# A change to a kernel

A Trainium2 kernel in raw Bass. Each change is traced through the code before it is run; then its result is given, and at the end why.

## The inputs

The reference program's inputs, by name, type and shape:

~~~text
x: float32 [16, 256, 256]
cond_256: float32 [16, 64]
cond_64: float32 [16, 64]
mask_SxS_bk1: bool [256, 256]
L0_cond_input_basis: float32 [64, 256]
L0_cond_mode_to_rank: float32 [64, 64]
L0_cond_output_basis: float32 [64, 256]
L1_cond_Wq: float32 [256, 256]
L1_cond_Wk: float32 [256, 256]
L1_cond_Wv: float32 [256, 256]
L1_cond_Wo: float32 [256, 256]
L1_cond_g1w: float32 [256, 64]
L1_cond_g1b: float32 [256]
L1_cond_b1w: float32 [256, 64]
L1_cond_b1b: float32 [256]
L1_cond_g2w: float32 [256, 64]
L1_cond_g2b: float32 [256]
L1_cond_b2w: float32 [256, 64]
L1_cond_b2b: float32 [256]
L1_cond_gate_w: float32 [1024, 256]
L1_cond_hid_w: float32 [1024, 256]
L1_cond_out_w: float32 [256, 1024]
L2_cond_Wqkv: float32 [768, 256]
L2_cond_bqkv: float32 [768]
L2_cond_Wout: float32 [256, 256]
L2_cond_bout: float32 [256]
L2_cond_Wc1: float32 [256, 320]
L2_cond_bc1: float32 [256]
L2_cond_Wc2: float32 [16, 256]
L2_cond_bc2: float32 [16]
L2_cond_We1: float32 [256, 64]
L2_cond_be1: float32 [256]
L2_cond_We2: float32 [256, 256]
L2_cond_be2: float32 [256]
L2_cond_ln_g: float32 [256]
L2_cond_ln_b: float32 [256]
L3_cond_Wq: float32 [256, 256]
L3_cond_Wk: float32 [256, 256]
L3_cond_Wv: float32 [256, 256]
L3_cond_Wo: float32 [256, 256]
L3_cond_rms_scale: float32 [256]
L3_cond_Wc: float32 [512, 64]
L3_cond_bc: float32 [512]
~~~

## The kernel

This version passes the check below. Parts that the changes do not touch are left out, as marked.

~~~python
from contextlib import ExitStack
import numpy as np
import concourse.bass as bass
from concourse import mybir
F32 = mybir.dt.float32
F32R = mybir.dt.float32r
BF16 = mybir.dt.bfloat16
ALU = mybir.AluOpType
ACT = mybir.ActivationFunctionType
AX = mybir.AxisListType.X
P = 128
NBATCH, S, D = 16, 256, 256
H, HD = 16, 16
TC, DC = S // P, D // P
C = 64
CA = C + 1
FF = 1024
FC = FF // P
HG = 4
NG = H // HG
HW = 32
PBUF = 8
LAYERS = (1, 2, 3)
FI = 0.3 * 0.7
BIG = -1e30
SHIFT = 96
SCORE_ROWS, SHIFTED_ROWS = SHIFT, SHIFT + 2
G1, B1, G2, B2, C1, SPEC, RANK, FIELD, SILU = 0, 2, 4, 6, 8, 10, 11, 12, 14
NV = 15
class Event:
    def __init__(self, sem, per):
        self.sem, self.per = sem, per
    def at(self, b, k):
        return b * self.per + k
class Ring:
    def __init__(self, sem, banks, readers):
        self.banks, self.readers, self.uses = banks, readers, list(readers)
        self.full = Event(sem, len(readers))
    def bank(self, use):
        return self.banks[self.uses.index(use) % len(self.banks)]
    def wait_filled(self, eng, b, use):
        eng.wait_ge(self.full.sem, self.full.at(b, self.uses.index(use) + 1))
        return self.bank(use)
    def wait_free(self, pe, b, use):
        u, n = self.uses.index(use), len(self.banks)
        if u >= n:
            event, k = self.readers[self.uses[u - n]]
            pe.wait_ge(event.sem, event.at(b, k))
        else:
            event, _ = self.readers[self.uses[u::n][-1]]
            pe.wait_ge(event.sem, event.at(b, 0))
        return self.bank(use)
def order_of(layer):
    out = []
    def add(side, what, first=0, end=None):
        out.extend((side, what, n) for n in range(first, first + 1 if end is None else end))
    maxima_here = 13 if layer == 1 else 12
    between = {2: ("cond",), 6: ("xn",), 8: ("xT",)} if layer == 1 else {1: ("stage",), 6: ("xT",)}
    add("back", "vectors")
    for h in range(H):
        add("back", "probs", h)
        for what in between.get(h, ()):
            add("head", what)
        if h >= H - maxima_here:
            add("middle", "smax", h - (H - maxima_here))
        if h % HG == 1 and h > HG:
            add("back", "pv", h // HG - 1)
    add("back", "pv", NG - 1)
    if layer == 1:
        add("back", "tok")
        add("head", "q")
        add("back", "oT")
        add("head", "k")
        add("back", "wo")
        add("head", "split")
        add("middle", "smax", maxima_here, H - 1)
        add("head", "v")
        add("back", "yn")
        add("middle", "smax", H - 1)
        add("back", "yT")
        add("next", "load")
        add("next", "spec")
        add("middle", "max")
        add("next", "rank")
        add("back", "ffn", 0, FC)
        add("back", "down")
    else:
        add("middle", "smax", maxima_here, H)
        if layer == 2:
            add("back", "sumv")
        add("back", "tok")
        add("middle", "max")
        add("head", "q")
        add("head", "k")
        add("head", "split")
        add("back", "oT")
        add("head", "v")
        if layer == 2:
            add("head", "coh1")
        add("back", "wo")
        if layer == 2:
            add("head", "coh2")
        else:
            add("back", "mod")
        add("next", "load")
    return out
def cond_resid_kernel(nc, ins, out):
    with ExitStack() as ctx:
        def sb(name, shape, dt=F32):
            return ctx.enter_context(nc.sbuf_tensor(name, shape, dt))
        def sem(name):
            return ctx.enter_context(nc.semaphore(name))
        banks = [ctx.enter_context(nc.psum_tensor(f"bank{i}", [P, 512], F32)) for i in range(8)]
        o_bank = banks[6:8]
        probs = sb("probs", [P, PBUF, TC, S])
        probs_flat = probs[:, :, :, :].rearrange("p h t s -> p (h t s)")
        class Carver:
            def __init__(self, flat):
                self.flat, self.at = flat, 0
            def __call__(self, shape):
                size = int(np.prod(shape[1:]))
                piece = self.flat[0:shape[0], self.at:self.at + size]
                self.at += size
                if len(shape) == 2:
                    return piece
                names = [f"d{i}" for i in range(len(shape) - 1)]
                return piece.rearrange(f"p ({' '.join(names)}) -> p {' '.join(names)}", **dict(zip(names, shape[1:])))
        setup, ffn = Carver(probs_flat), Carver(probs_flat)
        ot_raw = sb("ot_raw", [P, NG, S])
        setup_more = Carver(ot_raw[:, :, :].rearrange("p g s -> p (g s)"))
        ident = sb("ident", [P, P])
        ident_bf = sb("ident_bf", [P, P], BF16)
        below = setup([C, C])
        ones = sb("ones", [P, P])
        raw, raw_t = setup([C, C]), setup([C, C])
        cond_a = sb("cond_a", [CA, NBATCH])
        cond_w = setup([CA, 10, P])
        we1 = setup([CA, D])
        we2 = setup([P, DC, D])
        be2 = setup([1, D])
        ln_gb = setup([NBATCH, 2, D])
        pe_t = setup([P, DC, S])
        w_basis = sb("w_basis", [P, DC, C])
        w_outb = sb("w_outb", [C, D])
        w_gate, w_hid = sb("w_gate", [P, DC, FF]), sb("w_hid", [P, DC, FF])
        wqkvo = {1: sb("wqkvo1", [P, 4, DC, D])}
        for n, over in ((2, w_gate), (3, w_hid)):
            wqkvo[n] = over[:, :, :].rearrange("p a (b d) -> p (a b) d", d=D).rearrange("p (m c) d -> p m c d", c=DC)
        w_down = sb("w_down", [P, FC, D])
        w_c1 = sb("w_c1", [P, DC, D])
        w_c2 = sb("w_c2", [P, DC, H])
        bqk = sb("bqk", [P, 4])
        bv_rows, bout_rows = sb("bv_rows", [P, D]), sb("bout_rows", [P, D])
        bc2_rows = sb("bc2_rows", [P, H])
        w_mod = sb("w_mod", [CA, 2 * D])
        rms_rows = sb("rms_rows", [P, D])
        mask_q, mask_k = sb("mask_q", [P, TC, S], mybir.dt.uint8), sb("mask_k", [P, TC, S], mybir.dt.uint8)
        big_q, big_k = sb("big_q", [P, TC, S], BF16), sb("big_k", [P, TC, S], BF16)
        some_key = sb("some_key", [P, TC])
        half = sb("half", [P, TC])
        guard = sb("guard", [P, TC])
        xres = sb("xres", [P, NBATCH, TC, D])
        cvec = sb("cvec", [P, NV, NBATCH])
        qs = [sb(f"qs{i}", [P, H, S], F32R) for i in range(2)]
        ks = [sb(f"ks{i}", [P, H, S], F32R) for i in range(2)]
        vp = [sb(f"vp{i}", [P, TC, H, HW]) for i in range(2)]
        coh = [sb(f"coh{i}", [P, TC, H]) for i in range(2)]
        cur_f, cur_b = sb("cur_f", [P, NV]), sb("cur_b", [P, NV])
        x_in, xt_in = sb("x_in", [P, TC, D]), sb("xt_in", [P, DC, S])
        h_spec, h_rank = sb("h_spec", [C, S]), sb("h_rank", [C, S])
        xn = sb("xn", [P, TC, D])
        xt = sb("xt", [P, DC, S])
        qk = sb("qk", [P, 4, S])
        qk_hi, qk_lo = sb("qk_hi", [P, 4, S], F32R), sb("qk_lo", [P, 4, S], F32R)
        rowmax = sb("rowmax", [P, TC, H])
        nm_hi, nm_lo = sb("nm_hi", [H, S], F32R), sb("nm_lo", [H, S], F32R)
        rz = sb("rz", [P, TC, H])
        on = sb("on", [P, TC, D])
        ot = sb("ot", [P, DC, S])
        stat = sb("stat", [P, 3, TC])
        statb = sb("statb", [P, 3, TC])
        y = sb("y", [P, TC, D])
        yn = sb("yn", [P, TC, D])
        yt = sb("yt", [P, DC, S])
        th, act1 = ffn([P, 2, S]), ffn([P, 2, S])
        hm = ffn([P, FC, S])
        c1t = xt_in
        zz, ez = sb("zz", [P, TC, H]), sb("ez", [P, TC, H])
        mod_l = sb("mod_l", [CA, P])
        mod_a, mod_s = x_in[:, 0, :], x_in[:, 1, :]
        gj, gj_row = setup_more([C, 2 * C]), setup_more([C, 2 * C])
        gj_c = setup([C, 4])
        tinv, tinv_t, qmat, sgn = (setup([C, C]) for _ in range(4))
        mtr = sb("mtr", [C, P])
        keys_left = xn
        a1 = setup([P, DC, NBATCH])
        fld = setup_more([NBATCH, 3, D])
        fs = setup([NBATCH, 8])
        fld_t = setup([P, DC, NBATCH])
        th_c = setup([C, NBATCH])
        s_ld0, s_ld = sem("s_ld0"), {n: sem(f"s_ld{n}") for n in LAYERS}
        s_memset = sem("s_memset")
        s_vch, s_pe0, s_act0, s_pool0 = sem("s_vch"), sem("s_pe0"), sem("s_act0"), sem("s_pool0")
        s_gj_row, s_gj_bc, s_gj_up = sem("s_gj_row"), sem("s_gj_bc"), sem("s_gj_up")
        s_setup = sem("s_setup")
        def ev(name, per):
            return Event(sem(name), per)
        x_loaded, h_spec_ok, h_rank_ok, x1_ok = ev("x_loaded", 32), ev("h_spec_ok", 1), ev("h_rank_ok", 1), ev("x1_ok", 1)
        sq1, ms1, inv1, xn_ok = ev("sq1", TC), ev("ms1", 1), ev("inv1", 1), ev("xn_ok", TC)
        y_ok, sq2, ms2, inv2 = ev("y_ok", 1), ev("sq2", TC), ev("ms2", 1), ev("inv2", 1)
        yn_ok, yt_ok, xy_ok = ev("yn_ok", TC), ev("yt_ok", DC), ev("xy_ok", 1)
        th_ok, act1_ok, hm_ok = ev("th_ok", FC), ev("act1_ok", FC), ev("hm_ok", FC)
        c1_ok, zz_ok, ez_ok, coh_ok = ev("c1_ok", DC), ev("zz_ok", 1), ev("ez_ok", 1), ev("coh_ok", 3)
        sumv_ok = ev("sumv_ok", 1)
        rz_coh, on_field, attn2_ok = ev("rz_coh", TC), ev("on_field", TC), ev("attn2_ok", 1)
        rz_some, attn3_ok, sq3, ms3, inv3 = ev("rz_some", TC), ev("attn3_ok", 1), ev("sq3", TC), ev("ms3", 1), ev("inv3", 1)
        mod_l_ok, mod_ok, mod_sum, stored = ev("mod_l_ok", 1), ev("mod_ok", 2), ev("mod_sum", 4), ev("stored", 16)
        class Layer:
            def __init__(self, n):
                self.n = n
                self.cur_f, self.cur_b = ev(f"cur_f{n}", 1), ev(f"cur_b{n}", 1)
                self.staged, self.xt = ev(f"staged{n}", 1), ev(f"xt{n}", DC)
                self.q, self.k, self.vp = ev(f"q{n}", 1), ev(f"k{n}", 1), ev(f"vp{n}", 1)
                self.qk_hi, self.qk_lo, self.stacked = ev(f"qk_hi{n}", 1), ev(f"qk_lo{n}", 1), ev(f"stacked{n}", 16 * 12)
                self.rowmax, self.nm, self.shifted = ev(f"rowmax{n}", H), ev(f"nm{n}", 2), ev(f"shifted{n}", 32)
                self.probs, self.pv, self.o_raw = ev(f"probs{n}", H), ev(f"pv{n}", NG), ev(f"o_raw{n}", 2)
                self.rz, self.on, self.ot, self.x_new = ev(f"rz{n}", TC), ev(f"on{n}", TC), ev(f"ot{n}", 1), ev(f"x_new{n}", 1)
                head = {"spec": (h_spec_ok, 1), "rank": (h_rank_ok, 1), "cond": (x1_ok, 1)} if n == 1 else {}
                head |= {"xT": (self.xt, DC), "q": (self.q, 1), "k": (self.k, 1), "v": (self.vp, 1)}
                if n == 2:
                    head |= {"coh1": (c1_ok, DC), "coh2": (zz_ok, 1)}
                self.head = Ring(sem(f"head_full{n}"), banks[0:2], head)
                middle = {f"s{h}": (self.rowmax, h + 1) for h in range(H)} | {"max": (self.nm, 2)}
                self.middle = Ring(sem(f"middle_full{n}"), banks[2:4], middle)
                back = {f"p{h}": (self.probs, h + 1) for h in range(H)}
                back |= {"tok0": (self.on, 1), "tok1": (self.on, 2), "oT": (self.ot, 1)}
                back |= {"wo": ((y_ok, attn2_ok, attn3_ok)[n - 1], 1)}
                if n == 1:
                    back |= {"yT": (yt_ok, DC)} | {f"ffn{f}": (hm_ok, f + 1) for f in range(FC)} | {"down": (self.x_new, 1)}
                if n == 3:
                    back |= {"mod": (mod_ok, 2)}
                self.back = Ring(sem(f"back_full{n}"), banks[4:6], back)
        lay = {n: Layer(n) for n in LAYERS}
        L3 = lay[3]
        def run_layer(eng, L, step):
            order = order_of(L.n)
            def phase(b, par, *sides):
                for side, what, n in order:
                    if side in sides:
                        ahead = ("back", "middle", "head", "next").index(side)
                        step(what, n, b + ahead, (par + ahead) % 2)
            phase(-3, 1, "next")
            phase(-2, 0, "head", "next")
            phase(-1, 1, "middle", "head", "next")
            phase(0, 0, "back", "middle", "head", "next")
            phase(1, 1, "back", "middle", "head", "next")
            with eng.Fori(1, NBATCH // 2 - 2) as j:
                phase(2 * j, 0, "back", "middle", "head", "next")
                phase(2 * j + 1, 1, "back", "middle", "head", "next")
            phase(NBATCH - 4, 0, "back", "middle", "head", "next")
            phase(NBATCH - 3, 1, "back", "middle", "head")
            phase(NBATCH - 2, 0, "back", "middle")
            phase(NBATCH - 1, 1, "back")
        def layer_gate(eng, n):
            if n == 1:
                eng.wait_ge(s_setup, 1)
            else:
                eng.wait_ge(lay[n - 1].x_new.sem, NBATCH)
            eng.wait_ge(s_ld[n], 16 * len(loads[n]))
        def rows(name, n):
            return ins[name].rearrange("(a d) -> a d", a=1).to_broadcast([n, ins[name].shape[0]])
        loads0 = [(ident, "ident"), (raw, "raw"), (raw_t, "raw_t"), (below, "below"), (cond_a, "cond_a"),
                  (cond_w, "cond_w"), (we1, "we1"), (we2, "we2"), (be2, "be2"), (ln_gb, "ln_gb"), (pe_t, "pe_t"),
                  (w_basis, "w_basis"), (w_outb, "w_outb"), (mask_q, "mask_q"), (mask_k, "mask_k"),
                  (bqk, "bqk")]
        loads = {
            1: [(wqkvo[1], "wqkvo1"), (w_gate, "w_gate"), (w_hid, "w_hid"), (w_down, "w_down")],
            2: [(wqkvo[2], "wqkvo2"), (w_c1, "w_c1"), (w_c2, "w_c2"), (bv_rows, "bv"), (bout_rows, "bout"), (bc2_rows, "bc2")],
            3: [(wqkvo[3], "wqkvo3"), (w_mod, "w_mod"), (rms_rows, "rms")],
        }
        mark = {}
        block = ctx.enter_context(nc.Block())
        @block.vector
        def _(dve):
            count = [0]
            def link(a):
                count[0] += 1
                a.then_inc(s_vch, 1)
                dve.wait_ge(s_vch, count[0])
            dve.wait_ge(s_ld0, 16 * (len(loads0) + 2))
            link(dve.tensor_copy(ident_bf[:], ident[:]))
            link(dve.tensor_scalar(bqk[:, 0:DC], bqk[:, 0:DC], HD ** -0.5, None, ALU.mult))
            link(dve.tensor_scalar(big_q[:], mask_q[:], BIG, None, ALU.mult))
            link(dve.tensor_scalar(big_k[:], mask_k[:], BIG, None, ALU.mult))
            link(dve.tensor_scalar(keys_left[:], mask_q[:], -1.0, 1.0, ALU.mult, ALU.add))
            link(dve.tensor_reduce(some_key[:], keys_left[:], AX, ALU.add))
            link(dve.reciprocal(stat[:, 0, :], some_key[:]))
            link(dve.tensor_tensor(some_key[:], some_key[:], stat[:, 0, :], ALU.mult))
            dve.wait_ge(s_pe0, 1)
            link(dve.tensor_copy(cvec[:, 0:10, :], banks[4][:, 0:10 * NBATCH].rearrange("p (v b) -> p v b", v=10)))
            dve.wait_ge(s_act0, 1)
            link(dve.scalar_tensor_tensor(th_c[:], th_c[:], 1.0, cond_a[0:C, :], ALU.add, ALU.mult))
            dve.wait_ge(s_memset, 5)
            link(dve.tensor_scalar(cvec[0:C, SILU, :], th_c[:], 0.5, None, ALU.mult))
            link(dve.tensor_scalar(a1[:], banks[5][:, 0:DC * NBATCH].rearrange("p (c b) -> p c b", c=DC), 0.0, None, ALU.max))
# ... lines 306 to 365 left out
            for n in LAYERS:
                L = lay[n]
                hd, md, bk = L.head, L.middle, L.back
                def step(what, k, b, par):
                    if what == "load":
                        dve.wait_ge(L.xt.sem, L.xt.at(b, 0))
                        if n == 2:
# ... lines 373 to 390 left out
                    if what == "k":
                        dve.wait_ge(L.qk_lo.sem, L.qk_lo.at(b, 0))
                        bank = hd.wait_filled(dve, b, "k")
                        if n == 2:
                            for c in range(DC):
                                a = dve.tensor_scalar(qk[:, DC + c, :], bank[:, c * S:(c + 1) * S], bqk[:, DC + c:DC + c + 1], None, ALU.add)
                        else:
                            a = dve.tensor_copy(qk[:, DC:2 * DC, :], bank[:, :].rearrange("p (c s) -> p c s", c=DC))
                        a.then_inc(L.k.sem, 1)
                    if what == "split":
                        dve.wait_ge(L.q.sem, L.q.at(b, 1))
                        dve.wait_ge(L.k.sem, L.k.at(b, 1))
                        if not (isinstance(b, int) and b < 2):
                            dve.wait_ge(L.pv.sem, L.pv.at(b - 1, 0))
                        dve.wait_ge(L.stacked.sem, L.stacked.at(b, 0))
                        dve.tensor_copy(qk_hi[:], qk[:]).then_inc(L.qk_hi.sem, 1)
                    if what == "v" and n == 2:
                        if not (isinstance(b, int) and b < 2):
                            dve.wait_ge(L.pv.sem, L.pv.at(b - 1, 0))
                        bank = hd.wait_filled(dve, b, "v")
# ... lines 411 to 414 left out
                    if what == "coh2":
# ... lines 416 to 424 left out
                        dve.tensor_scalar(coh[par][:], coh[par][:], 1.0 - FI, None, ALU.mult).then_inc(coh_ok.sem, 1)
                    if what == "smax":
                        bank = md.wait_filled(dve, b, f"s{k}")
                        dve.tensor_reduce(rowmax[:, :, k:k + 1], bank[:, :].rearrange("p (t s) -> p t s", t=TC), AX, ALU.max)\
                            .then_inc(L.rowmax.sem, 1)
                    if what == "max":
# ... lines 431 to 434 left out
                        dve.scalar_tensor_tensor(nm_lo[:], bank[0:H, 0:S], -1.0, nm_hi[:], ALU.mult, ALU.subtract).then_inc(L.nm.sem, 1)
                    if what == "pv" and k % 2 == 1:
                        dve.wait_ge(L.pv.sem, L.pv.at(b, k + 1))
                        dve.tensor_copy(ot_raw[:, k - 1:k + 1, :], o_bank[k // 2][:, :].rearrange("p (g s) -> p g s", g=2)).then_inc(L.o_raw.sem, 1)
                    if what == "tok":
                        for t in range(TC):
# ... lines 441 to 453 left out
                            if n == 2:
                                dve.wait_ge(L.on.sem, L.on.at(b, t + 1))
                                dve.wait_ge(sumv_ok.sem, sumv_ok.at(b, 1))
                                dve.scalar_tensor_tensor(on[:, t, :], o_bank[0][:, 0:D], cur_b[:, FIELD + t:FIELD + t + 1], on[:, t, :],
                                                         ALU.mult, ALU.add).then_inc(on_field.sem, 1)
                    if what == "wo" and n == 1:
                        bank = bk.wait_filled(dve, b, "wo")
                        dve.wait_ge(xy_ok.sem, xy_ok.at(b, 0))
                        dve.tensor_tensor(y[:], bank[:, :].rearrange("p (t d) -> p t d", t=TC), xres[:, b, :, :], ALU.add).then_inc(y_ok.sem, 1)
                    if what == "wo" and n == 2:
                        bank = bk.wait_filled(dve, b, "wo")
                        dve.tensor_tensor(y[:], bank[:, :].rearrange("p (t d) -> p t d", t=TC),
# ... lines 466 to 500 left out
        def _(sp):
# ... lines 502 to 506 left out
            def load_layer(n):
                for tile, name in loads[n]:
                    src = ins[name]
                    if len(src.shape) == 1:
                        src = rows(name, P)
                    sp.dma_start(tile[:], src).then_inc(s_ld[n], 16)
            load_layer(1)
            for n in LAYERS:
                L = lay[n]
# ... lines 516 to 519 left out
                def step(what, k, b, par):
                    if what == "load" and n == 1:
                        sp.wait_ge(x1_ok.sem, x1_ok.at(b, 0))
                        sp.wait_ge(s_setup, 1)
                        sp.dma_start(x_in[:], ins["x"][b].rearrange("(t p) d -> p t d", p=P)).then_inc(x_loaded.sem, 16)
                        sp.dma_start(xt_in[:], ins["x_t"][b]).then_inc(x_loaded.sem, 16)
                    if what == "split":
                        sp.wait_ge(L.qk_hi.sem, L.qk_hi.at(b, 1))
                        for r, (q_part, k_part) in enumerate(((qk_hi, qk_hi), (qk_lo, qk_hi), (qk_hi, qk_lo))):
# ... lines 529 to 547 left out
        def _(pool):
# ... lines 549 to 563 left out
            for n in LAYERS:
                L = lay[n]
                def step(what, k, b, par):
                    if what == "cond":
                        rsqrt(b, stat, sq1, ms1, inv1)
                    if what == "split":
                        pool.wait_ge(L.qk_hi.sem, L.qk_hi.at(b, 1))
                        pool.wait_ge(L.stacked.sem, L.stacked.at(b, 0))
                        pool.tensor_tensor(qk_lo[:], qk[:], qk_hi[:], ALU.subtract).then_inc(L.qk_lo.sem, 1)
                    if what == "yn":
                        rsqrt(b, statb, sq2, ms2, inv2)
                        pool.tensor_tensor(xres[:, b, :, :], xres[:, b, :, :], y[:], ALU.add).then_inc(xy_ok.sem, 1)
                    if what == "wo" and n == 3:
                        pool.wait_ge(mod_ok.sem, mod_ok.at(b, 0))
                        pool.wait_ge(L.cur_b.sem, L.cur_b.at(b, 1))
                        pool.tensor_tensor(mod_l[:], ones[0:CA, :], cur_b[0:CA, SILU:SILU + 1].to_broadcast([CA, P]), ALU.mult).then_inc(mod_l_ok.sem, 1)
                        rsqrt(b, statb, sq3, ms3, inv3)
                def rsqrt(b, st, sq, ms, inv):
                    pool.wait_ge(sq.sem, sq.at(b, TC))
                    pool.tensor_tensor(st[:, 1, :], st[:, 0, :], guard[:], ALU.add).then_inc(ms.sem, 1)
                    pool.wait_ge(ms.sem, ms.at(b, 1))
                    pool.tensor_tensor(st[:, 2, :], st[:, 1, :], half[:], ALU.pow).then_inc(inv.sem, 1)
# ... lines 586 to 588 left out
        def _(act):
# ... lines 590 to 594 left out
            for n in LAYERS:
                L = lay[n]
                hd, md, bk = L.head, L.middle, L.back
                def step(what, k, b, par):
                    if what == "spec":
                        t = hd.wait_filled(act, b, "spec")
                        act.wait_ge(L.cur_f.sem, L.cur_f.at(b, 1))
                        act.activation(h_spec[:], t[0:C, 0:S], ACT.Identity, scale=cur_f[0:C, SPEC:SPEC + 1]).then_inc(h_spec_ok.sem, 1)
                    if what == "rank":
                        t = hd.wait_filled(act, b, "rank")
                        act.activation(h_rank[:], t[0:C, 0:S], ACT.Identity, scale=cur_f[0:C, RANK:RANK + 1]).then_inc(h_rank_ok.sem, 1)
                    if what == "cond":
# ... lines 607 to 609 left out
                    if what == "xT":
                        bank = hd.wait_filled(act, b, "xT")
                        for c in range(DC):
                            src = bank[:, c * S:(c + 1) * S]
                            if n == 1:
                                a = act.activation(xt[:, c, :], src, ACT.Identity, scale=cur_f[:, G1 + c:G1 + c + 1],
                                                   bias=cur_f[:, B1 + c:B1 + c + 1])
                            else:
                                a = act.copy(xt[:, c, :], src)
                            a.then_inc(L.xt.sem, 1)
                    if what == "q":
                        act.wait_ge(L.qk_lo.sem, L.qk_lo.at(b, 0))
                        bank = hd.wait_filled(act, b, "q")
                        if n == 2:
                            for c in range(DC):
                                a = act.activation(qk[:, c, :], bank[:, c * S:(c + 1) * S], ACT.Identity,
                                                   scale=HD ** -0.5, bias=bqk[:, c:c + 1])
                        else:
                            a = act.activation(qk[:, 0:DC, :], bank[:, :].rearrange("p (c s) -> p c s", c=DC), ACT.Copy, scale=HD ** -0.5)
                        a.then_inc(L.q.sem, 1)
                    if what == "v" and n != 2:
                        if not (isinstance(b, int) and b < 2):
                            act.wait_ge(L.pv.sem, L.pv.at(b - 1, 0))
                        bank = hd.wait_filled(act, b, "v")
# ... lines 634 to 643 left out
                    if what == "probs":
                        bank = bk.wait_filled(act, b, f"p{k}")
                        act.wait_ge(L.pv.sem, L.pv.at(b, 0 if k < PBUF else (k - PBUF) // HG + 1))
                        act.activation(probs[:, k % PBUF, :, :], bank[:, :].rearrange("p (c s) -> p c s", c=TC), ACT.Exp)\
                            .then_inc(L.probs.sem, 1)
                    if what == "oT":
                        bank = bk.wait_filled(act, b, "oT")
                        act.copy(ot[:], bank[:, :].rearrange("p (c s) -> p c s", c=DC)).then_inc(L.ot.sem, 1)
                    if what == "wo" and n == 1:
                        act.wait_ge(y_ok.sem, y_ok.at(b, 1))
                        for t in range(TC):
                            act.activation(yn[:, t, :], y[:, t, :], ACT.Square, scale=D ** -0.5, accum_out=statb[:, 0, t:t + 1]).then_inc(sq2.sem, 1)
                    if what == "wo" and n == 3:
                        bank = bk.wait_filled(act, b, "wo")
                        act.wait_ge(L.x_new.sem, L.x_new.at(b, 0))
# ... lines 659 to 674 left out
        def _(pe):
# ... lines 676 to 708 left out
            for n in LAYERS:
                L = lay[n]
                hd, md, bk = L.head, L.middle, L.back
                w = wqkvo[n]
                def outputs_first(bank, weights, acts):
                    for c in range(DC):
                        for i in range(DC):
                            m = pe.matmul(bank[:, c * S:(c + 1) * S], weights[:, i, c * P:(c + 1) * P], acts[:, i, :],
                                          start=(i == 0), stop=(i == DC - 1))
                    return m
                def tokens_first(bank, acts, weights, n_in=DC, width=D):
                    for t in range(TC):
                        for i in range(n_in):
                            m = pe.matmul(bank[:, t * width:(t + 1) * width], acts[:, i, t * P:(t + 1) * P], weights[:, i, :],
                                          start=(i == 0), stop=(i == n_in - 1))
                    return m
                def transposes(bank, src):
                    for c in range(DC):
                        for t in range(TC):
                            m = pe.transpose(bank[:, c * S + t * P:c * S + (t + 1) * P], src[:, t, c * P:(c + 1) * P], ident[:])
                    return m
                def step(what, k, b, par):
                    if what == "spec":
                        pe.wait_ge(x_loaded.sem, x_loaded.at(b, 32))
                        hd.wait_free(pe, b, "spec")
                        for c in range(DC):
                            m = pe.matmul(hd.bank("spec")[0:C, 0:S], w_basis[:, c, :], xt_in[:, c, :], start=(c == 0), stop=(c == DC - 1))
                        m.then_inc(hd.full.sem, 1)
                    if what == "rank":
                        pe.wait_ge(h_spec_ok.sem, h_spec_ok.at(b, 1))
                        hd.wait_free(pe, b, "rank")
                        pe.matmul(hd.bank("rank")[:, 0:S], mtr[:], h_spec[:], start=True, stop=True).then_inc(hd.full.sem, 1)
                    if what == "cond":
                        pe.wait_ge(h_rank_ok.sem, h_rank_ok.at(b, 1))
# ... lines 743 to 746 left out
                    if what == "xT":
                        if n == 1:
                            pe.wait_ge(xn_ok.sem, xn_ok.at(b, 2))
                        else:
                            pe.wait_ge(L.staged.sem, L.staged.at(b, 1))
                        hd.wait_free(pe, b, "xT")
# ... lines 753 to 763 left out
                    if what == "coh2":
                        pe.wait_ge(c1_ok.sem, c1_ok.at(b, 2))
                        hd.wait_free(pe, b, "coh2")
                        tokens_first(hd.bank("coh2"), c1t, w_c2, width=H).then_inc(hd.full.sem, 1)
                    if what == "smax":
                        if k == 0:
                            pe.wait_ge(L.stacked.sem, L.stacked.at(b, 16 * 12))
# ... lines 771 to 818 left out
                    if what == "oT":
                        done = on_field if n == 2 else L.on
                        pe.wait_ge(done.sem, done.at(b, TC))
                        bk.wait_free(pe, b, "oT")
# ... lines 823 to 840 left out
                    if what == "down":
                        bk.wait_free(pe, b, "down")
                        for f in range(FC):
                            if f == FC - 1:
                                pe.wait_ge(hm_ok.sem, hm_ok.at(b, FC))
                            for t in range(TC):
                                m = pe.matmul(bk.bank("down")[:, t * D:(t + 1) * D], hm[:, f, t * P:(t + 1) * P], w_down[:, f, :],
                                              start=(f == 0 and t == 0), stop=(f == FC - 1 and t == TC - 1))
                        m.then_inc(bk.full.sem, 1)
                    if what == "mod":
# ... lines 851 to 855 left out
def chunked(a):
    return np.ascontiguousarray(a.reshape(-1, P, a.shape[1]).transpose(1, 0, 2))
def by_dim(a):
    return a.reshape(*a.shape[:-1], 2, 8, HD).swapaxes(-1, -2).reshape(a.shape)
def position_table():
    pos = np.arange(S, dtype=np.float32)
    inv = np.float32(10000.0) ** np.repeat(np.arange(0, D, 2, dtype=np.float32) / np.float32(D), 2)
    return np.sin(pos[:, None] / inv[None, :]).astype(np.float32)
# ... lines 864 to 894 left out
def kernel(**inputs):
# ... lines 896 to 899 left out
    for name, a in layouts({k: np.asarray(a) for k, a in inputs.items()}).items():
        a = np.ascontiguousarray(a)
        arrays[f"in_{name}"] = a
        ins[name] = nc.dram_tensor(f"in_{name}", a.shape, mybir.dt.from_np(a.dtype), kind="ExternalInput").ap()
    out = nc.dram_tensor("out", (NBATCH, S, D), F32, kind="ExternalOutput").ap()
# ... lines 905 to 908 left out
~~~

## The check

Each version is built for the chip and then run in the instruction-level simulator with its race detector on. The run must end, and the outputs must be finite and agree with the reference within bounds. A version can fail by a data race, a semaphore race, a deadlock, NaN or inf, wrong values, a read of memory that it has not written, or a refusal by the build. The simulator fills memory that was never written with NaN and refuses most reads of bytes that still belong to an earlier tile.

## Change 1, to the kernel above

~~~diff
--- before.py
+++ after.py
@@ -54,34 +54,35 @@
     out = []
     def add(side, what, first=0, end=None):
         out.extend((side, what, n) for n in range(first, first + 1 if end is None else end))
-    maxima_here = 13 if layer == 1 else 12
+    maxima_here = 11 if layer == 1 else 12
     between = {2: ("cond",), 6: ("xn",), 8: ("xT",)} if layer == 1 else {1: ("stage",), 6: ("xT",)}
     add("back", "vectors")
     for h in range(H):
         add("back", "probs", h)
         for what in between.get(h, ()):
             add("head", what)
+        if h == 11 and layer == 1:
+            add("next", "load")
         if h >= H - maxima_here:
             add("middle", "smax", h - (H - maxima_here))
         if h % HG == 1 and h > HG:
             add("back", "pv", h // HG - 1)
     add("back", "pv", NG - 1)
     if layer == 1:
+        add("head", "q")
         add("back", "tok")
-        add("head", "q")
+        add("head", "k")
+        add("head", "split")
         add("back", "oT")
-        add("head", "k")
+        add("head", "v")
         add("back", "wo")
-        add("head", "split")
-        add("middle", "smax", maxima_here, H - 1)
-        add("head", "v")
+        add("middle", "smax", maxima_here, H - 2)
+        add("next", "spec")
         add("back", "yn")
-        add("middle", "smax", H - 1)
+        add("middle", "smax", H - 2, H)
         add("back", "yT")
-        add("next", "load")
-        add("next", "spec")
+        add("next", "rank")
         add("middle", "max")
-        add("next", "rank")
         add("back", "ffn", 0, FC)
         add("back", "down")
     else:
~~~

### Trace

1. The hunks, in order:
   - `maxima_here` for layer 1 goes from 13 to 11 (middle banks 2 and 3, `rowmax`).
   - `("next","load")` moves into the head loop at h == 11 (`x_in`, `xt_in`, `cur_f`, `x_loaded`, `cur_f1`).
   - `q` goes ahead of `tok`. `k` and `split` go ahead of `oT`, and `v` ahead of `wo` (`qk`, `qk_hi`, `qk_lo`, `qs`, `ks`, `vp`).
   - The late maxima become 11..13 and 14..15, with `spec` between `wo` and `yn`.
   - `rank` goes after `yT` and before `max`.
   - No shape, buffer or semaphore is added. Layers 2 and 3 keep their lists.

2. Are all maxima emitted once and in ring order? The loop tests `h >= H - maxima_here`, so h ≥ 5. h=5 gives s0, h=10 gives s5, h=15 gives s10. `add(..., 11, 14)` gives 11, 12, 13 and `add(..., 14, 16)` gives 14, 15, then `max`. That is 17 fills, matching the ring dictionary. s0 waits through `self.uses[u::n][-1]`, which is `max` (index 16), so on `nm.at(b,0)`. `rowmax` is therefore not overwritten before the previous maximum has been read.

3. Does the head ring still fill in its order? The dictionary is spec 0, rank 1, cond 2, xT 3, q 4, k 5, v 6, on banks 0,1,0,1,0,1,0. One phase fills cond, xT, q, k, v of batch b+2, then spec and rank of b+3. Spec waits for `vp.at(b,0)`, produced by ACT in `v`, now earlier still. Rank waits for `k.at(b,0)`. The count at spec is 7b+1, as wanted. Had spec passed v, the counts would have broken; it does not.

4. Can the early load overwrite `x_in` or `xt_in` in use? SP waits `x1_ok.at(b, 0)`. With back batch 0, next is 3, so it needs 3 increments: cond of batches 0, 1, 2. Cond of 2 sits at h=2, before h=11. Batch 2's chain is spec, `h_spec_ok`, rank, `h_rank_ok`, cond, `x1_ok`, so its PE reads of `xt_in` are behind that value. The old SP order also put split's `qk_hi` wait ahead of the load, and that accidental ordering is gone. A late reader of `x_in` would now be exposed. The cond and xn bodies are partly left out; the printed name and gate make `x1_ok` the release. The PE `xT` waits for `xn_ok`, not for `x_in`.

5. Are load counts mixed? Each batch adds 16+16, and PE waits `x_loaded.at(b,32)`, e.g. 128 for batch 3. The Trainium skill's DMA page warns that two in-flight transfers sharing a semaphore make intermediate counts meaningless. Here the full 32 is awaited, and the next pair starts only after `x1_ok`, which lies beyond that wait.

6. Does DVE overwrite `cur_f` early, or wait for ever? It waits `xt.at(b,0)`: for b=3, six increments, the two of batch 2 coming from ACT at h=8. Those activations are the readers of G1 and B1; spec and rank of batch 2 precede them. For the first trip b=0 the value is 0; in phase -2, b=1 needs 2, given by head batch 0 at h=8. Printed q and k of layer 1 read no `cur_f`. The body of v is partly left out.

7. Can split touch `qs[par]` while back batch b still reads it? Head b+2 has the same parity. DVE waits `pv.at(b+1,0)` = 4(b+1), all pv through batch b, before `qk_hi`; SP's copies wait for `qk_hi`. The last pv is issued before q in the new list, so the wait is satisfiable. The TensorE page says matmuls complete in program order, so the score matmuls are finished too. V has the same guard for `vp`.

8. `qk` reuse: ACT q waits `qk_lo.at(b,0)`, and DVE k does likewise. Pool's subtraction follows `qk_hi`, so both readers are done. `qk_hi` and `qk_lo` each wait `stacked.at(b,0)`, 192 per batch.

9. Does the shuffled tail form a cycle?
   - PE runs q, tok, k, oT, v, wo, s11..s13, spec, s14, s15, yT, rank, max.
   - DVE runs tok, k, split, wo, s11..s13, yn, s14, s15, max.
   - ACT runs q, oT, v, wo, spec, later rank.
   - DVE split needs q (ACT, earlier) and k (DVE, earlier). PE oT needs `on` from tok. DVE yn needs Pool's rsqrt, which needs ACT's squares in wo. PE rank needs ACT spec, which needs PE spec.
   - Pool reaches yn after split, whose `qk_hi` is earlier in DVE.

   Every printed wait points backwards or inside its own step.

10. `h_spec` and `h_rank`: ACT spec of b+3 waits for a PE fill issued after rank of b+2. ACT rank waits for a fill issued after cond of b+2. Both WAR pairs are ordered by PE's program order and the full semaphore.

11. Back ring and the FFN overlay: p0..p15, tok, oT, wo, yT, ffn, down keep their relative order, so `th`, `act1` and `hm` over `probs` see the same guards. `max` still precedes the next phase's probs, which need the shifted rows. The last phases drop "next" after NBATCH-4, whose load is batch 15, so no extra trip occurs.

12. Forecast: no printed line yields a fault. The riskiest new access is the early write of `x_in` and `xt_in`, closed by `sp.wait_ge(x1_ok.sem, x1_ok.at(b, 0))`; the `cur_f` write is closed by the `xt` wait. What remains is a hidden reader in the cond, xn or v bodies. A pass is expected.

Verdict before the run: it passes the check (chance of passing: 86 in 100).

### Result

The version passed the check.

## Why change 1 passed

A near version deadlocked:

~~~text
DeadlockException: Deadlock detected!
simulate(): machine quiescent with 24 timeline(s) still parked — deadlock:
  Core 0: DVE waits for ACT, ACT waits for PE, PE waits for DVE.
  The program has branches, so an instruction said to be still to come may never run.
  Core 0: DVE is stuck at I-1308 (TensorScalarPtr, kernel.py:374): c1_ok (Sem131) is 0 and must be >= 2. ACT I-5026 (Activation, kernel.py:638) would add 1, but ACT is stuck at it; 15 more instructions would add to it.
[cut]
~~~

From that version to this one:

~~~diff
--- before.py
+++ after.py
@@ -62,5 +62,5 @@
         for what in between.get(h, ()):
             add("head", what)
-        if h == 11:
+        if h == 11 and layer == 1:
             add("next", "load")
         if h >= H - maxima_here:
@@ -104,4 +104,5 @@
         else:
             add("back", "mod")
+        add("next", "load")
     return out
 def cond_resid_kernel(nc, ins, out):
~~~

The moved `load` could most easily have hung DVE, because it waits for earlier work of the batch before it. In layer 1 that work has already been issued. DVE waits `L.xt.at(b, 0)`, and ACT produces `xt` at h=8, before the load at h=11. SP waits `x1_ok.at(b, 0)`, and cond is at h=2. The first trip that needs a positive value is phase -2: load of batch 1 needs `xt` >= 2, from head batch 0 at h=8.

The near version's test was `if h == 11:` for every layer. Layer 2's load has an extra branch, `if n == 2:`. The message shows DVE stuck there with `c1_ok` 0, needing 2. Since `c1_ok` counts DC = 2 per batch, this is load of batch 1, in phase -2. It waits for coh1 of batch 0, which stands after the `h` loop. coh1 shares a head bank with k, so PE's `wait_free` for coh1 needs DVE's `L.k` increment, and DVE issues k only after the load. That closes DVE, ACT, PE; PE's exact instruction is not named, so that link is likely.

The code decides the case: an engine may not wait for work that depends on its own later instructions. `and layer == 1` and the trailing `add("next", "load")` keep layer 2's load behind coh1.

The trace in hindsight. The forecast was right. Step 6 decided it, with the `xt` wait met at h=8; step 4 did the same for SP and `x1_ok`. Recounts agree: 17 middle fills, 128 for `x_loaded`, 6 for `xt`, 192 for `stacked`, batch 15 for the last load. Step 9 lists only the tail for cycles and leaves out the moved load; steps 4 and 6 cover it. Steps 4 and 6 lean on partly left-out cond, xn and v bodies, and step 9 on unprinted PE, ACT and SP parts. The pass settles the doubt about a hidden reader of `x_in` or `cur_f` for the simulator's check; a chip run was not run.

To carry over. When a prefetch step moves earlier in an order list shared by several engines and layers, check for each layer that every event its waits name is produced by a step already issued, starting with the first prologue phase whose threshold is above zero.
